# A change to a kernel

A Trainium2 kernel in Tile for eight cores. Each change is traced through the code before it is run; then its result is given, and at the end why.

## The inputs

From the reference program:

~~~python
kernel_name = 'mk_adaln_ffn_d1_seqx_r8_3888e0'
~~~

The reference program's inputs, by name, type and shape, before any split over the cores:

~~~text
x: bfloat16 [8, 128, 256]
cond_2048: bfloat16 [8, 256]
L0_cond_Wq: bfloat16 [128, 128]
L0_cond_Wk: bfloat16 [128, 128]
L0_cond_Wv: bfloat16 [128, 128]
L0_cond_b: bfloat16 [1]
L0_ffn_w_gate: bfloat16 [1024, 256]
L0_ffn_w_up: bfloat16 [1024, 256]
L0_ffn_w_down: bfloat16 [256, 1024]
L0_ffn_ln_weight: bfloat16 [1024]
~~~

## The kernel

This version passes the check below.

~~~python
import math
import concourse.bass as bass
import concourse.tile as tile
from concourse import mybir
from concourse.libnrt import CoreAddress, get_dma_mask_from_physical, logical_to_physical_core_id
BF = mybir.dt.bfloat16
F16 = mybir.dt.float16
F32 = mybir.dt.float32
ALU = mybir.AluOpType
ACT = mybir.ActivationFunctionType
AX = mybir.AxisListType
MAGIC = 1536.0
ALLC = ("core_a", "core_b", "hbm")
GROUPS = [list(range(8))]
SC = 1.0 / math.sqrt(8.0)
def input_shard_spec():
    return {
        "x": (ALLC, None, None),
        "cond_2048": (ALLC, None),
        "L0_ffn_w_gate": (ALLC, None),
        "L0_ffn_w_up": (ALLC, None),
        "L0_ffn_w_down": (None, ALLC),
    }
def kernel(tc: tile.TileContext, ins: dict, outs: list) -> None:
    nc = tc.nc
    out = outs[0]
    ET = mybir.EngineType
    with (
        tc.sbuf_pool(name="sb", bufs=1) as sb,
        tc.sbuf_pool(name="pp", bufs=5) as pp,
        tc.psum_pool(name="ps_t", bufs=1) as ps_t,
        tc.manual_schedule(),
    ):
        def t(shape, dt, name):
            return sb.tile(shape, dt, name=name)
        wk, wq, wv = (t([128, 128], BF, n) for n in ("wk", "wq", "wv"))
        xs = t([128, 256], BF, "xs")
        wg, wu = t([128, 256], BF, "wg"), t([128, 256], BF, "wu")
        wd = t([128, 2, 128], BF, "wd")
        mk = t([128, 2], BF, "mk")
        mrow = t([128, 256], BF, "mrow")
        lnw = t([128, 1024], BF, "lnw")
        every = t([128, 8, 3], F32, "every")
        qg, qud = t([128, 8, 256], BF, "qg"), t([128, 8, 512], BF, "qud")
        qu, qd = qud[:, :, 0:256], qud[:, :, 256:512]
        parts_in = [(r0, r1, t([128, r1 - r0, 256], BF, "in%d" % r0)) for r0, r1 in ((1, 2), (2, 5), (5, 7), (7, 8))]
        nc.sync.dma_start(out=wq[:], in_=ins["L0_cond_Wq"][:, :])
        nc.sync.dma_start(out=wk[:], in_=ins["L0_cond_Wk"][:, :])
        nc.sync.dma_start(out=xs[:], in_=ins["x"][0, :, :])
        nc.sync.dma_start(out=wv[:], in_=ins["L0_cond_Wv"][:, :])
        nc.sync.dma_start(out=mk[:], in_=ins["cond_2048"][0, :].rearrange("(t p) -> p t", p=128))
        nc.sync.dma_start(out=wg[:], in_=ins["L0_ffn_w_gate"][:, :])
        nc.sync.dma_start(out=wu[:], in_=ins["L0_ffn_w_up"][:, :])
        nc.sync.dma_start(out=wd[:], in_=ins["L0_ffn_w_down"][:, :].rearrange("(t p) i -> p t i", p=128))
        for c in range(2):
            f = slice(c * 512, (c + 1) * 512)
            nc.sync.dma_start(out=lnw[:, f], in_=ins["L0_ffn_ln_weight"][f].unsqueeze(0).broadcast_to([128, f.stop - f.start]))
        nc.sync.dma_start(out=mrow[:], in_=ins["cond_2048"][0, :].unsqueeze(0).broadcast_to([128, 256]))
        pid = nc.sync.partition_id()
        onesb = t([128, 512], BF, "onesb")
        ones = t([128, 128], F32, "ones")
        dmy = t([128, 1], F32, "dmy")
        nc.vector.memset(onesb[:], 1.0)
        nc.vector.memset(ones[:], 1.0)
        nc.scalar.activation(dmy[:], ones[:, 0:1], ACT.Exp)
        ident, identh = t([128, 128], BF, "ident"), t([128, 128], F16, "identh")
        nc.gpsimd.affine_select(out=ident[:], in_=onesb[:, 0:128], pattern=[[-1, 128]], compare_op=ALU.is_equal,
                                fill=0.0, base=0, channel_multiplier=1)
        bm, bm0 = t([128, 8], F32, "bm"), t([128, 16], F32, "bm0")
        tok = t([128, 32], BF, "tok")
        nc.gpsimd.memset(tok[:], 0.0)
        bm1, bo = t([128, 16], F32, "bm1"), t([128, 16], BF, "bo")
        nc.gpsimd.affine_select(out=bm0[:], in_=ones[:, 0:16], pattern=[[-8, 16]], compare_op=ALU.is_ge,
                                fill=0.0, base=0, channel_multiplier=1)
        nc.gpsimd.affine_select(out=bm1[:], in_=bm0[:], pattern=[[8, 16]], compare_op=ALU.is_ge,
                                fill=0.0, base=7, channel_multiplier=-1)
        nc.vector.tensor_tensor(bm[:], bm1[:, 0:8], bm1[:, 8:16], ALU.add)
        for _, _, d in parts_in:
            nc.vector.memset(d[:].bitcast(F32), 0.0)
        id127 = t([128, 128], BF, "id127")
        ph_m = t([128, 1], F32, "ph_m")
        nc.gpsimd.memset(ph_m[:], -0.5)
        nc.gpsimd.tensor_copy(bo[:], bm1[:])
        nc.gpsimd.tensor_copy(identh[:], ident[:])
        nc.gpsimd.tensor_scalar(id127[:], ident[:], 127.0, 1.0, ALU.mult, ALU.mult)
        pw_ = ps_t.tile([128, 512], F32, name="warm", tag="d")
        def warm(n, cols=128):
            for _ in range(n):
                nc.tensor.matmul(pw_[:, 0:cols], lhsT=onesb[:, 0:128], rhs=onesb[:, 0:cols], start=True, stop=True)
        yn = t([128, 2, 128], BF, "yn")
        mean = t([128, 3], F32, "mean")
        with tc.collective(replica_groups=GROUPS, shared_outs=[every[:], qg[:], qud[:]] + [d[:] for _, _, d in parts_in], sems=7) as cc:
            with tc.psum_pool(name="ps_s", bufs=2) as ps_s:
                warm(13)
                wkT, wqT, wvT = (t([128, 128], BF, n) for n in ("wkT", "wqT", "wvT"))
                pTq = ps_t.tile([128, 128], BF, name="pTq", tag="c")
                nc.tensor.transpose(pTq[:], wq[:], ident[:])
                nc.vector.tensor_copy(wqT[:], pTq[:])
                warm(2)
                pTk = ps_s.tile([128, 128], BF, name="pTk", tag="ps")
                nc.tensor.transpose(pTk[:], wk[:], ident[:])
                nc.vector.tensor_copy(wkT[:], pTk[:])
                warm(3)
                pK = [ps_t.tile([128, 128], F32, name="pK0", tag="b"), ps_s.tile([128, 128], F32, name="pK1", tag="ps")]
                pQ = ps_t.tile([128, 256], F32, name="pQ", tag="a")
                nc.tensor.matmul(pQ[:], lhsT=wqT[:], rhs=xs[:], start=True, stop=True)
                nc.tensor.matmul(pK[0][:], lhsT=wkT[:], rhs=xs[:, 0:128], start=True, stop=True)
                nc.tensor.matmul(pK[1][:], lhsT=wkT[:], rhs=xs[:, 128:256], start=True, stop=True)
                kT, qT = t([128, 256], BF, "kT"), t([128, 256], BF, "qT")
                km = t([128, 8, 256], BF, "km")
                nc.scalar.activation(qT[:], pQ[:], ACT.Copy)
                nc.vector.tensor_scalar(km[:, 0, 0:128], pK[0][:], bm[:, 0:1], None, ALU.mult)
                nc.scalar.activation(km[:, 0, 128:256], pK[1][:], ACT.Copy, scale=bm[:, 0:1])
                for k in range(2):
                    nc.scalar.activation(kT[:, k * 128 : (k + 1) * 128], pK[k][:], ACT.Copy)
                pTv = ps_t.tile([128, 128], BF, name="pTv", tag="c")
                nc.tensor.transpose(pTv[:], wv[:], ident[:])
                warm(2)
                nc.tensor.matmul(pw_[:, 0:64], lhsT=onesb[0:64, 0:128], rhs=onesb[0:64, 0:64], start=True, stop=True, tile_position=(0, 0))
                pe_tiles, ps_tiles = {}, {}
                def mask_k(eng, u):
                    eng.tensor_scalar(km[:, u, :], kT[:], bm[:, u : u + 1], 1.0, ALU.mult, ALU.mult)
                def s_mm(u):
                    ps = ps_s.tile([128, 2, 2, 256], F32, name="ps", tag="ps")
                    ps_tiles[u] = ps
                    for k in range(2):
                        for r in range(2):
                            nc.tensor.matmul(ps[:, r, k, :], lhsT=km[64 * r : 64 * r + 64, u, k * 128 : (k + 1) * 128],
                                             rhs=qT[64 * r : 64 * r + 64, :], start=True, stop=True, tile_position=(64 * r, 0))
                def s_exp(u):
                    if u == 7:
                        pe_tiles[u] = [t([128, 2, 256], BF, "pe7%d" % r) for r in range(2)]
                        for r in range(2):
                            nc.scalar.activation(pe_tiles[u][r][:], ps_tiles[u][:, r], ACT.Exp, scale=SC)
                    else:
                        pe = pp.tile([128, 2, 2, 256], BF, name="pe")
                        pe_tiles[u] = [pe[:, r] for r in range(2)]
                        nc.scalar.activation(pe[:], ps_tiles[u][:], ACT.Exp, scale=SC)
                va = t([128, 2, 16, 9], BF, "va")
                def s_pv(u, group):
                    if u == group[0]:
                        p = ps_t.tile([128, len(group), 4, 9], F32, name="py%d" % u, tag={0: "a", 5: "c", 6: "b"}[u])
                        py.update({v: (p, i) for i, v in enumerate(group)})
                    p, i = py[u]
                    for r in range(2):
                        for qt in range(2):
                            for k in range(2):
                                nc.tensor.matmul(p[:, i, 2 * qt + r, :],
                                                 lhsT=pe_tiles[u][r][:, k, qt * 128 : (qt + 1) * 128],
                                                 rhs=va[:, k, 8 * r + u, :], start=(k == 0), stop=(k == 1))
                ps0 = [ps_s.tile([128, 2, 512], F32, name="ps", tag="ps")] + [ps_t.tile([128, 256], F32, name="ps0%s" % g, tag=g) for g in "bd"]
                where0 = ((ps0[0][:, 0, 0:256], ps0[0][:, 1, 0:256]), (ps0[1][:], ps0[2][:]))
                for k in range(2):
                    for r in range(2):
                        nc.tensor.matmul(where0[k][r], lhsT=km[64 * r : 64 * r + 64, 0, k * 128 : (k + 1) * 128],
                                         rhs=qT[64 * r : 64 * r + 64, :], start=True, stop=True, tile_position=(64 * r, 0))
                pe = pp.tile([128, 2, 2, 256], BF, name="pe")
                pe_tiles[0] = [pe[:, r] for r in range(2)]
                nc.scalar.activation(pe[:, :, 0, :], ps0[0][:, :, 0:256], ACT.Exp, scale=SC)
                for r in range(2):
                    nc.scalar.activation(pe[:, r, 1, :], where0[1][r], ACT.Exp, scale=SC)
                mask_k(nc.vector, 1)
                nc.vector.tensor_copy(wvT[:], pTv[:])
                s_mm(1)
                s_exp(1)
                mkf = t([128, 2], F32, "mkf")
                nc.gpsimd.tensor_copy(mkf[:], mk[:])
                for k in range(2):
                    nc.gpsimd.tensor_copy(va[:, k, :, 8:9], mk[:, k : k + 1].unsqueeze(2).broadcast_to([128, 16, 1]))
                mask_k(nc.gpsimd, 4)
                mask_k(nc.gpsimd, 5)
                pv = ps_t.tile([128, 2, 128], F32, name="pv", tag="b")
                for k in range(2):
                    nc.tensor.matmul(pv[:, k, :], lhsT=xs[:, k * 128 : (k + 1) * 128], rhs=wvT[:], start=True, stop=True)
                part, parts = t([128, 3], F32, "part"), t([128, 3], F32, "parts")
                nc.vector.tensor_reduce(part[:, 0:1], wg[:], axis=AX.X, op=ALU.add, apply_absolute_value=True)
                mask_k(nc.vector, 2)
                nc.vector.tensor_reduce(part[:, 1:2], wu[:], axis=AX.X, op=ALU.add, apply_absolute_value=True)
                nc.vector.tensor_reduce(part[:, 2:3], wd[:].rearrange("p a b -> p (a b)"), axis=AX.X, op=ALU.add, apply_absolute_value=True)
                mask_k(nc.vector, 3)
                pw = ps_t.tile([128, 768], BF, name="pw", tag="c")
                for i, w in enumerate((wg, wu)):
                    for k in range(2):
                        nc.tensor.transpose(pw[:, i * 256 + k * 128 : i * 256 + (k + 1) * 128], w[:, k * 128 : (k + 1) * 128], ident[:])
                for k in range(2):
                    nc.tensor.transpose(pw[:, 512 + k * 128 : 512 + (k + 1) * 128], wd[:, k, :], ident[:])
                s_mm(2)
                s_exp(2)
                psum_ = ps_t.tile([128, 3], F32, name="psum_", tag="a")
                nc.tensor.matmul(psum_[:], lhsT=ones[:], rhs=part[:], start=True, stop=True)
                nc.vector.tensor_copy(parts[:], psum_[:])
                cc.remote_dma_broadcast_einops(every[:], parts[:], remote_sem=cc.sems[0], repeat="R p f -> S p R f")
                for k in range(2):
                    nc.vector.tensor_scalar(va[:, k, :, 0:8], pv[:, k, :].rearrange("p (h d) -> p h d", d=8), mkf[:, k : k + 1], None, ALU.mult)
                sqk, sqq = t([128, 256], BF, "sqk"), t([128, 256], BF, "sqq")
                nc.gpsimd.tensor_tensor(sqk[:], kT[:], kT[:], ALU.mult)
                nc.vector.tensor_tensor(sqq[:], qT[:], qT[:], ALU.mult)
                mask_k(nc.gpsimd, 6)
                mask_k(nc.gpsimd, 7)
                chk, nbm = t([128, 2], BF, "chk"), t([128, 2], F32, "nbm")
                nc.gpsimd.tensor_tensor(nbm[:], mkf[:], mkf[:], ALU.mult)
                nc.gpsimd.tensor_tensor(nbm[:], nbm[:], mkf[:], ALU.subtract)
                nc.gpsimd.tensor_tensor(nbm[:], nbm[:], nbm[:], ALU.mult)
                nc.gpsimd.tensor_tensor(chk[:, 0:1], nbm[:, 0:1], nbm[:, 1:2], ALU.add)
                nc.gpsimd.tensor_tensor(chk[:, 1:2], mkf[:, 0:1], mkf[:, 1:2], ALU.add)
                cc.wait_inc(cc.sems[0], 16, acquire=[every[:]])
                py = {}
                pw_ = ps_t.tile([128, 512], F32, name="warm", tag="d")
                warm(1, 384)
                tot, thr, nthr = (t([128, 3], F32, n) for n in ("tot", "thr", "nthr"))
                neg, tern = t([128, 768], BF, "neg"), t([128, 768], BF, "tern")
                nc.vector.tensor_reduce(tot[:], every[:].rearrange("p a b -> p b a"), axis=AX.X, op=ALU.add)
                nc.vector.tensor_scalar(mean[:], tot[:], 1.0 / 262144.0, 1e-5, ALU.mult, ALU.max)
                nc.vector.tensor_scalar(nthr[:], mean[:], -0.5, None, ALU.mult)
                nc.vector.tensor_scalar(thr[:], mean[:], 0.5, None, ALU.mult)
                def tern_n(i):
                    s = slice(i * 256, (i + 1) * 256)
                    nc.vector.tensor_scalar(neg[:, s], pw[:, s], nthr[:, i : i + 1], None, ALU.is_lt)
                def tern_s(i):
                    s = slice(i * 256, (i + 1) * 256)
                    nc.vector.scalar_tensor_tensor(tern[:, s], pw[:, s], thr[:, i : i + 1], neg[:, s], ALU.is_gt, ALU.subtract)
                tern_n(0)
                tern_s(0)
                cc.remote_dma_broadcast_einops(qg[:], tern[:, 0:256], remote_sem=cc.sems[1], repeat="R p f -> S p R f")
                ynv = yn[:].rearrange("p q (r j d) -> p j (q r) d", j=8, d=8)
                rc = t([128, 8, 4, 1], F32, "rc")
                GA, GB, GC = range(0, 5), range(5, 6), range(6, 8)
                def norm_r(g):
                    nc.vector.reciprocal(rc[:, g.start : g.stop], py[g.start][0][:, :, :, 8:9])
                def norm_m(g):
                    js = slice(g.start, g.stop)
                    nc.vector.tensor_tensor(ynv[:, js], py[g.start][0][:, :, :, 0:8], rc[:, js].broadcast_to([128, len(g), 4, 8]), ALU.mult)
                s_mm(3)
                s_exp(3)
                s_pv(0, GA)
                warm(1, 128)
                s_mm(4)
                s_exp(4)
                s_pv(1, GA)
                pn = ps_t.tile([16, 2, 256], F32, name="pn", tag="b")
                for i, x in enumerate((sqk, sqq)):
                    nc.tensor.matmul(pn[:, i, :], lhsT=bo[:], rhs=x[:], start=True, stop=True)
                mx, bad = t([16, 2], F32, "mx"), t([16, 1], BF, "bad")
                nc.vector.tensor_reduce(mx[:], pn[:], axis=AX.X, op=ALU.max)
                tern_n(1)
                nc.vector.tensor_scalar(bad[:], mx[:, 0:1], mx[:, 1:2], 32768.0, ALU.mult, ALU.is_gt)
                tern_s(1)
                s_mm(5)
                s_exp(5)
                s_pv(2, GA)
                warm(1, 128)
                s_mm(6)
                s_exp(6)
                s_pv(3, GA)
                pf = ps_t.tile([1, 2], F32, name="pf", tag="b")
                nc.tensor.matmul(pf[:, 0:1], lhsT=onesb[0:16, 0:1], rhs=bad[:], start=True, stop=False)
                nc.tensor.matmul(pf[:, 0:1], lhsT=onesb[:, 0:1], rhs=chk[:, 0:1], start=False, stop=True)
                nc.tensor.matmul(pf[:, 1:2], lhsT=onesb[:, 0:1], rhs=chk[:, 1:2], start=True, stop=True)
                none, fli = t([1, 1], F32, "none"), t([1, 1], mybir.dt.int32, "fli")
                nc.vector.tensor_scalar(none[:], pf[:, 1:2], 0.5, None, ALU.is_lt)
                tern_n(2)
                nc.vector.tensor_scalar(fli[:], pf[:, 0:1], none[:], 0.0, ALU.add, ALU.is_gt)
                tern_s(2)
                cc.remote_dma_broadcast_einops(qud[:], tern[:, 256:768], remote_sem=cc.sems[2], repeat="R p f -> S p R f")
                cc.wait_inc(cc.sems[1], 16, acquire=[qg[:]])
                cc.wait_inc(cc.sems[2], 16, acquire=[qud[:]])
                s_mm(7)
                s_exp(7)
                s_pv(4, GA)
                warm(2, 512)
                warm(1, 256)
                flag = nc.values_load(fli[0:1, 0:1], engines=[ET.PE, ET.Activation, ET.DVE], min_val=0, max_val=1,
                                      skip_runtime_bounds_check_because="the result of a comparison")
                norm_r(GA)
                norm_m(GA)
                s_pv(5, GB)
                norm_r(GB)
                norm_m(GB)
                pyt = ps_t.tile([128, 257], F32, name="pyt", tag="a")
                nc.vector.memset(pyt[:, 256:257], 1e-5)
                s_pv(6, GC)
                def exact():
                    vr = t([128, 2, 16, 9], BF, "vr")
                    nm, mb = t([128, 256], F32, "nm"), t([128, 256], F32, "mb")
                    pv_ = ps_t.tile([128, 2, 128], F32, name="pv_", tag="c")
                    for k in range(2):
                        nc.tensor.matmul(pv_[:, k, :], lhsT=xs[:, k * 128 : (k + 1) * 128], rhs=wvT[:], start=True, stop=True)
                    nc.vector.memset(vr[:], 1.0)
                    for k in range(2):
                        nc.vector.tensor_copy(vr[:, k, :, 0:8], pv_[:, k, :].rearrange("p (h d) -> p h d", d=8))
                    nc.vector.tensor_scalar(nm[:], mrow[:], SC, None, ALU.mult)
                    nc.vector.tensor_scalar(mb[:], mrow[:], -1.0, 1e30, ALU.add, ALU.mult)
                    sm, pr, mm = t([128, 2, 256], F32, "sm"), t([128, 2, 256], BF, "pr"), t([128, 2], F32, "mm")
                    prT, rx, yh = t([128, 2, 2, 128], BF, "prT"), t([128, 2, 1], F32, "rx"), t([128, 2, 8], F32, "yh")
                    for h in range(16):
                        r, u = h // 8, h % 8
                        ps = ps_s.tile([128, 2, 512], F32, name="psx", tag="ps")
                        for q in range(2):
                            nc.tensor.matmul(ps[:, 0, q * 256 : (q + 1) * 256], lhsT=qT[64 * r : 64 * r + 64, q * 128 : (q + 1) * 128],
                                             rhs=km[64 * r : 64 * r + 64, u, :], start=True, stop=True, tile_position=(64 * r, 0))
                        for q in range(2):
                            nc.vector.tensor_tensor(sm[:, q, :], ps[:, 0, q * 256 : (q + 1) * 256], nm[:], ALU.mult)
                            nc.vector.tensor_tensor(sm[:, q, :], sm[:, q, :], mb[:], ALU.add)
                        nc.vector.tensor_reduce(mm[:], sm[:], axis=AX.X, op=ALU.max, negate=True)
                        for q in range(2):
                            nc.scalar.activation(pr[:, q, :], sm[:, q, :], ACT.Exp, bias=mm[:, q : q + 1])
                        pt = ps_t.tile([128, 2, 2, 128], BF, name="pt", tag="c")
                        for q in range(2):
                            for k in range(2):
                                nc.tensor.transpose(pt[:, k, q, :], pr[:, q, k * 128 : (k + 1) * 128], ident[:])
                        nc.vector.tensor_copy(prT[:], pt[:])
                        px = ps[:, 1, 0:18].rearrange("p (q e) -> p q e", e=9)
                        for q in range(2):
                            for k in range(2):
                                nc.tensor.matmul(px[:, q, :], lhsT=prT[:, k, q, :], rhs=vr[:, k, h, :], start=(k == 0), stop=(k == 1))
                        nc.vector.reciprocal(rx[:], px[:, :, 8:9])
                        nc.vector.tensor_tensor(yh[:], px[:, :, 0:8], rx[:].broadcast_to([128, 2, 8]), ALU.mult)
                        nc.scalar.activation(yn[:, :, 8 * h : 8 * h + 8], yh[:], ACT.Copy)
                    nc.scalar.activation(tok[:], ones[:, 0:32], ACT.Copy)
                s_pv(7, GC)
                norm_r(GC)
                norm_m(GC)
                with tc.If(flag != 0, preferred_fallthrough_block=False):
                    exact()
            nc.scalar.activation(dmy[:], ones[:, 0:1], ACT.Silu)
            with tc.psum_pool(name="ps_f", bufs=1, reuse_waits="tile") as ps_f:
                py127 = [ps_f.tile([128, 128], F32, name="py127%d" % q, tag="f%d%d" % (1 + q, q)) for q in range(2)]
                nc.tensor.matmul(pw_[:, 0:32], lhsT=onesb[:, 0:128], rhs=tok[:], start=True, stop=True)
                for p, i in (((pyt[:, 0:128], pyt[:, 128:256]), ident), ([p[:] for p in py127], id127)):
                    for q in range(2):
                        nc.tensor.matmul(p[q], lhsT=yn[:, q, :], rhs=i[:], start=True, stop=True)
                warm(4, 512)
                warm(1, 128)
                am, sx, seen, zero, seen2, seen3 = (t([128, 1], F32, n) for n in ("am", "sx", "seen", "zero", "seen2", "seen3"))
                nc.vector.tensor_reduce(am[:], pyt[:], axis=AX.X, op=ALU.max, apply_absolute_value=True)
                nc.vector.tensor_copy(seen[:, 0:1], py127[0][:, 0:1])
                nc.vector.reciprocal(sx[:], am[:])
                xm = [t([128, 128], F16, "xm%d" % k) for k in range(2)]
                xqT = [t([128, 128], BF, "xqT%d" % k) for k in range(2)]
                pxt = [ps_t.tile([128, 128], F16, name="pxt%d" % k, tag="bc"[k]) for k in range(2)]
                nc.vector.tensor_scalar(xm[0][:], py127[0][:], sx[:], MAGIC, ALU.mult, ALU.add)
                nc.scalar.activation(xm[1][:], py127[1][:], ACT.Copy, scale=sx[:], bias=MAGIC)
                for k in range(2):
                    nc.tensor.transpose(pxt[k][:], xm[k][:], identh[:])
                warm(1, 128)
                for k in range(2):
                    nc.vector.tensor_scalar(xqT[k][:], pxt[k][:], MAGIC, None, ALU.subtract)
                ag, aue, raue, epsa, md = (t([128, 1], F32, n) for n in ("ag", "aue", "raue", "epsa", "md"))
                nc.gpsimd.tensor_scalar(ag[:], am[:], mean[:, 0:1], 1.0 / 127.0, ALU.mult, ALU.mult)
                nc.gpsimd.tensor_scalar(aue[:], am[:], mean[:, 1:2], 1e5, ALU.mult, ALU.mult)
                nc.scalar.activation(seen3[:], ag[:], ACT.Copy)
                nc.vector.reciprocal(raue[:], aue[:])
                nc.gpsimd.tensor_scalar(epsa[:], raue[:], raue[:], 1e-6, ALU.mult, ALU.mult)
                nc.gpsimd.tensor_scalar(md[:], mean[:, 2:3], 1.0 / 127e5, 1.0, ALU.mult, ALU.mult)
                si, hp, sq = (t([128, 1024], BF, n) for n in ("si", "hp", "sq"))
                hl = t([128, 1025], BF, "hl")
                ss = t([128, 2], F32, "ss")
                C = [slice(c * 256, (c + 1) * 256) for c in range(4)]
                pgu = {}
                where = {(0, 0): (ps_t, "a"), (0, 1): (ps_t, "c"), (3, 0): (ps_t, "b"), (3, 1): (ps_t, "a")}
                for pair in (((0, 0),), ((1, 0),), ((0, 1),), ((1, 1),), ((2, 0),), ((3, 0),), ((2, 1),), ((3, 1),)):
                    for c, w in pair:
                        pool, tag = where.get((c, w), (ps_f, "f%d%d" % (c, w)))
                        pgu[c, w] = pool.tile([128, 256], F32, name="pgu%d%d" % (c, w), tag=tag)
                    for k in range(2):
                        for c, w in pair:
                            nc.tensor.matmul(pgu[c, w][:].rearrange("p (a b) -> p a b", b=128), lhsT=xqT[k][:],
                                             rhs=(qg, qu)[w][:, 2 * c : 2 * c + 2, k * 128 : (k + 1) * 128], start=(k == 0), stop=(k == 1))
                def silu(c):
                    nc.scalar.activation(si[:, C[c]], pgu[c, 0][:], ACT.Silu, scale=ag[:])
                def hprod(c):
                    nc.vector.tensor_tensor(hp[:, C[c]], si[:, C[c]], pgu[c, 1][:], ALU.mult)
                def square(c):
                    h = slice(c * 512, (c + 1) * 512)
                    nc.scalar.activation(sq[:, h], hp[:, h], ACT.Square, scale=1.0 / (32.0 * 127e5), accum_out=ss[:, c : c + 1])
                def hln(c, eng):
                    eng.tensor_tensor(hl[:, C[c]], hp[:, C[c]], lnw[:, C[c]], ALU.mult)
                for c in range(4):
                    silu(c)
                hprod(0)
                hprod(1)
                hln(1, nc.gpsimd)
                square(0)
                hln(0, nc.vector)
                hprod(2)
                hln(2, nc.gpsimd)
                nc.gpsimd.memset(zero[:], 0.0)
                hprod(3)
                square(1)
                nc.vector.tensor_reduce(hl[:, 1024:1025], hl[:, 0:512], axis=AX.X, op=ALU.max, apply_absolute_value=True)
                hln(3, nc.vector)
                v0, v, lim, lmd, limc = (t([128, 1], F32, n) for n in ("v0", "v", "lim", "lmd", "limc"))
                nc.gpsimd.tensor_tensor(v0[:], ss[:, 0:1], epsa[:], ALU.add)
                nc.gpsimd.tensor_tensor(v[:], v0[:], ss[:, 1:2], ALU.add)
                nc.gpsimd.tensor_tensor(lim[:], v[:], ph_m[:], ALU.pow)
                nc.gpsimd.tensor_tensor(lmd[:], lim[:], md[:], ALU.mult)
                nc.gpsimd.memset(parts[:], 0.0)
                nc.gpsimd.memset(tern[:, 0:768:256], 0.0)
                am2, ram, dq, sh, od = (t([128, 1], F32, n) for n in ("am2", "ram", "dq", "sh", "od"))
                nc.vector.tensor_copy(seen2[:], zero[:])
                nc.vector.tensor_reduce(am2[:], hl[:, 512:1025], axis=AX.X, op=ALU.max, apply_absolute_value=True)
                nc.vector.reciprocal(ram[:], am2[:])
                nc.vector.tensor_copy(limc[:], lim[:])
                nc.vector.tensor_scalar(sh[:], ram[:], 127.0, lim[:], ALU.mult, ALU.min)
                hm = [t([128, 256], F16, "hm%d" % c) for c in range(4)]
                hqT = [t([128, 256], BF, "hqT%d" % c) for c in range(4)]
                hq0 = [t([128, 128], BF, "hq0%d" % o) for o in range(2)]
                phT = [ps_t.tile([128, 256], F16, name="ph0", tag="c")]
                phT += [ps_f.tile([128, 256], F16, name="ph%d" % c, tag="f%d%d" % k) for c, k in ((1, (1, 0)), (2, (1, 1)), (3, (2, 0)))]
                warm(8, 512)
                for c in range(3):
                    nc.vector.tensor_scalar(hm[c][:], hl[:, C[c]], sh[:], MAGIC, ALU.mult, ALU.add)
                nc.scalar.activation(hm[3][:], hl[:, C[3]], ACT.Copy, scale=sh[:], bias=MAGIC)
                for c in (0, 1, 3, 2):
                    for o in range(2):
                        nc.tensor.transpose(phT[c][:, o * 128 : (o + 1) * 128], hm[c][:, o * 128 : (o + 1) * 128], identh[:])
                for o in range(2):
                    nc.vector.tensor_scalar(hq0[o][:], phT[0][:, o * 128 : (o + 1) * 128], MAGIC, None, ALU.subtract)
                nc.vector.tensor_scalar(hqT[1][:], phT[1][:], MAGIC, None, ALU.subtract)
                nc.vector.reciprocal(dq[:], sh[:])
                nc.vector.tensor_scalar(hqT[2][:], phT[2][:], MAGIC, None, ALU.subtract)
                nc.vector.tensor_tensor(od[:], dq[:], lmd[:], ALU.mult)
                nc.scalar.activation(hqT[3][:], phT[3][:], ACT.Copy, bias=-MAGIC)
                res = t([128, 256], BF, "res")
                po = [ps_t.tile([128, 128], F32, name="po%d" % hf, tag="bd"[hf]) for hf in range(2)]
                for hf, rs in ((0, (0,)), (1, (0,)), (0, (1,)), (1, (1,)), (0, (2, 3)), (1, (2, 3)), (0, (6, 7, 4, 5)), (1, (6, 7, 4, 5))):
                    for r in rs:
                        nc.tensor.matmul(po[hf][:], lhsT=hq0[r][:] if r < 2 else hqT[r // 2][:, (r % 2) * 128 : (r % 2 + 1) * 128],
                                         rhs=qd[:, r, hf * 128 : (hf + 1) * 128], start=(r == 0), stop=(r == 5))
                for hf in range(2):
                    s = slice(hf * 128, (hf + 1) * 128)
                    nc.vector.scalar_tensor_tensor(res[:, s], po[hf][:], od[:], xs[:, s], ALU.mult, ALU.add)
            for arm in tc.SwitchCoreId([ET.Pool]):
                rank = arm.logical % 8
                peers = [logical_to_physical_core_id(arm.logical - rank + r, arm.node_id_4) for r in range(8)]
                masks = [get_dma_mask_from_physical(p, peers[0]) for p in peers]
                if rank:
                    to = CoreAddress.from_physical(peers[0])
                    r0, dst, sem = next((r0, d, m) for (r0, r1, d), m in zip(parts_in, cc.sems[3:]) if r0 <= rank < r1)
                    for s in (slice(0, 256),) if rank >= 6 else (slice(0, 128), slice(128, 256)):
                        cc.remote_dma(dst[:, rank - r0, s], res[:, s], remote_sem=sem,
                                      pid=to.pnc, routing_id=to.rid, dma_engine_mask=masks[rank])
                else:
                    for (r0, r1, d), sem in zip(parts_in, cc.sems[3:]):
                        cc.wait_inc(sem, sum((1 if r >= 6 else 2) * masks[r].bit_count() for r in range(r0, r1)), acquire=[d[:]])
        nc.sync.dma_start(out=out[0, :, :], in_=res[:])
        with tc.If(pid == 0):
            for r0, r1, d in parts_in:
                nc.sync.dma_start(out=out[r0:r1, :, :].rearrange("b c t -> c b t"), in_=d[:])
~~~

## The check

Each version is built for the chip and then run in the instruction-level simulator with its race detector on. The run must end, and the outputs must be finite and agree with the reference within bounds. A version can fail by a data race, a semaphore race, a deadlock, NaN or inf, wrong values, a read of memory that it has not written, or a refusal by the build. The simulator fills memory that was never written with NaN and refuses most reads of bytes that still belong to an earlier tile. Tile gives a tile its slot at its first write; tiles of one tag take their slots in the order in which the code first writes them, while other ready work may be reordered; a deadlock over slots is found when the kernel is built. The race detector takes semaphore waits and drains, with what follows from them, as order. Queue order serves between TensorE's matmuls and transposes, except in the row-tile case below; on another engine it does not order a compute instruction's write after an earlier compute instruction's read, whatever the distance. It also counts as data races, when nothing orders them, two engines on one PSUM bank and 32-partition quadrant, reads included; two matmuls from different row tiles of one tiling mode into one bank and quadrant; and two Pool instructions in which different Q7 cores both read or both write the same 16 partitions, the cores being counted from each operand's start partition. A wait on an engine's compute instruction covers its earlier compute instructions. Most reads of SBUF or PSUM bytes last written under another tensor's name are refused, padding included.

## Change 1, to the kernel above

~~~diff
--- before.py
+++ after.py
@@ -389,10 +389,9 @@
                 square(1)
                 nc.vector.tensor_reduce(hl[:, 1024:1025], hl[:, 0:512], axis=AX.X, op=ALU.max, apply_absolute_value=True)
                 hln(3, nc.vector)
-                v0, v, lim, lmd, limc = (t([128, 1], F32, n) for n in ("v0", "v", "lim", "lmd", "limc"))
+                v0, lim, lmd, limc = (t([128, 1], F32, n) for n in ("v0", "lim", "lmd", "limc"))
                 nc.gpsimd.tensor_tensor(v0[:], ss[:, 0:1], epsa[:], ALU.add)
-                nc.gpsimd.tensor_tensor(v[:], v0[:], ss[:, 1:2], ALU.add)
-                nc.gpsimd.tensor_tensor(lim[:], v[:], ph_m[:], ALU.pow)
+                nc.gpsimd.scalar_tensor_tensor(lim[:], ss[:, 1:2], v0[:], ph_m[:], ALU.add, ALU.pow)
                 nc.gpsimd.tensor_tensor(lmd[:], lim[:], md[:], ALU.mult)
                 nc.gpsimd.memset(parts[:], 0.0)
                 nc.gpsimd.memset(tern[:, 0:768:256], 0.0)
~~~

### Trace

1. The diff has one hunk, in the tail of the layer-norm statistics.
- The name list loses `v`. Its [128, 1] F32 tile in pool `sb` disappears, and `v0`, `lim`, `lmd`, `limc` stay.
- Two Pool `tensor_tensor` calls, `v = v0 + ss[:, 1:2]` and `lim = v pow ph_m`, become one `nc.gpsimd.scalar_tensor_tensor(lim[:], ss[:, 1:2], v0[:], ph_m[:], ALU.add, ALU.pow)`.
- No PSUM bank, explicit semaphore, tag or loop index is touched.

2. Does anything still read `v`? The later Pool line is `nc.gpsimd.tensor_tensor(lmd[:], lim[:], md[:], ALU.mult)`. The DVE readers are `limc` and `sh`, and both take `lim`. The `v` in `py.update({v: (p, i) ...})` is a comprehension variable of its own. No printed line needs the removed tile.

3. Does the argument order give the same formula? The kernel's own use is `scalar_tensor_tensor(res[:, s], po[hf][:], od[:], xs[:, s], ALU.mult, ALU.add)`, meaning (po * od) + xs. Also `tern` is (pw > thr) - neg. So the form is (in0 op0 scalar) op1 in1.
The new line is therefore (ss1 + v0) pow ph_m, with `ph_m` memset to -0.5. The old line had `v` as base and `ph_m` as exponent. Base and exponent have not swapped. The sum v0 + ss1 commutes, so a single fp32 add gives the same value.

4. Could the base be zero or negative, giving inf? `ss` columns are sums of squares, and `epsa` is raue * raue * 1e-6. `aue` is `am * mean * 1e5`, where `mean` is at least 1e-5 and `am` at least 1e-5 through `nc.vector.memset(pyt[:, 256:257], 1e-5)`. All terms are nonnegative and `epsa` positive, exactly as the old pair saw them. The range does not change.

5. Who writes each operand before the read?
- `ss[:, 1:2]` is the `accum_out` of `square(1)`, on ScalarE, issued above.
- `v0` is the preceding Pool instruction.
- `ph_m` is `nc.gpsimd.memset(ph_m[:], -0.5)` near the start.
All 128 rows are written, under those names. The padding of the tiles is not read.

6. Is the new same-engine read ordered? `v0` is written by Pool and read as a pointer scalar by the next Pool instruction. Tile tracks the access and supplies the semaphore. A precedent in shape is `epsa` with `raue[:]` as pointer scalar, though DVE writes that one. Both operands start at partition 0, so each Q7 core handles its own 16 partitions in each instruction. No two cores share a group.
The ScalarE dependency formerly on `v` sits now on `lim`: one wait for ScalarE and one for Pool, the same pair of sources the removed add had.

7. Do the DVE observers still cover what they covered? `nc.vector.tensor_copy(seen2[:], zero[:])` follows Pool's memset of `zero`, which stands before `v0` and is unmoved. `nc.vector.tensor_copy(limc[:], lim[:])` waits for the producer of `lim`, now the fused instruction, and `sh` reads it afterwards. `lmd` has its own reader, `od`. Pool merely completes one instruction fewer, and Tile derives the counts from the trace. No cycle is added: `lim` needs only ScalarE and Pool results, and neither `square(1)` nor `hprod(3)` needs `lim`.

8. Is the instruction legal on Pool? The operands are all SBUF F32, [128, 1], at partition 0, so the rule that GpSimd cannot touch PSUM is kept. There is one pointer scalar, so the shared-dtype rule is met. The F32 output leaves no low-precision complaint.
Pool already runs `tensor_tensor` with `ALU.pow` and `tensor_scalar` with pointer scalars in this kernel. Every other `scalar_tensor_tensor` is on `nc.vector`, though. The Trainium skill says the compiler back end compares start partitions of that instruction's SBUF inputs; here they are all 0. It does not say whether Pool has a handler for it, nor whether `pow` is accepted there as the second op. This stays open: no printed line closes it.

9. Space falls by one small tile. The later memsets of `parts` and of `tern[:, 0:768:256]` keep their place.

10. Weighing: formula, operands, order, observers and memory all close. The riskiest new access is the pointer read of `v0[:]` immediately after its Pool write; its tracked dependency closes it. The one remaining risk is a build refusal of a three-operand instruction on Pool, which no printed line establishes. The forecast is a pass, with that refusal as the likeliest alternative.

Verdict before the run: it passes the check (chance of passing: 62 in 100).

### Result

The version was refused by the build.

~~~text
ValueError: I-935: Engine Pool is invalid for TensorScalarPtr instruction. Must be DVE. A scalar_tensor_tensor runs only on the Vector engine (DVE), and the compiler refuses the program. Use nc.vector.scalar_tensor_tensor
~~~

## Trying a fix

Step 8 left this open: the build rejects `scalar_tensor_tensor` on engine Pool and allows it only on DVE. Since `ph_m` is constant -0.5, Pool's `tensor_scalar` with pointer scalar `v0[:]` and that immediate keeps the fusion, without moving `pow` to an engine where nothing printed uses it.

~~~diff
--- before.py
+++ after.py
@@ -392,5 +392,5 @@
                 v0, lim, lmd, limc = (t([128, 1], F32, n) for n in ("v0", "lim", "lmd", "limc"))
                 nc.gpsimd.tensor_tensor(v0[:], ss[:, 0:1], epsa[:], ALU.add)
-                nc.gpsimd.scalar_tensor_tensor(lim[:], ss[:, 1:2], v0[:], ph_m[:], ALU.add, ALU.pow)
+                nc.gpsimd.tensor_scalar(lim[:], ss[:, 1:2], v0[:], -0.5, ALU.add, ALU.pow)
                 nc.gpsimd.tensor_tensor(lmd[:], lim[:], md[:], ALU.mult)
                 nc.gpsimd.memset(parts[:], 0.0)
~~~

Pool already runs `tensor_scalar` with one pointer scalar and one immediate, as in `aue`, so the refused form is gone. The value stays (ss1 + v0) pow -0.5, and the waits on ScalarE and Pool stay. `ph_m` is written but no longer read, which is harmless. The new risk is `pow` as second operation of this form, printed nowhere else; a pass is likelier. Chance of passing: 80 in 100.

The patched version was refused by the build.

~~~text
AssertionError: tensor_scalar on nc.gpsimd: op0=add and op1=pow must each be one of bypass, add, subtract, mult, max, min, is_equal, is_gt, is_ge, is_le, is_lt, the Pool engine's TENSOR_SCALAR op set (neuron-cc: NCC_IXCG966 "Instruction engine check failed (Pool)"; a bit-vector op pair is a Vector-engine-only form there, NCC_IBIR766). not_equal and the bit-vector ops run on nc.vector.tensor_scalar; divide, pow, mod and abs_max on neither engine's tensor_scalar
~~~

### A second try, on top of the first

The first fault is gone, but the first patch fell short: it carried `pow` into a form that rejects it. The message names op0=add and op1=pow: Pool's TENSOR_SCALAR set includes add and lacks pow, and neither engine's `tensor_scalar` takes pow. Change 1 had set this off by fusing the second add with the power. The form that the kernel above passed with is Pool `tensor_tensor` with `ph_m` as exponent. A repair has to return pow to that form and save the instruction elsewhere. The two adds can share one `tensor_scalar`: (ss0 + epsa) + ss1, with `epsa[:]` and `ss[:, 1:2]` as pointer scalars, both F32. That leaves two Pool instructions and no tile `v`, as change 1 intended. No other printed `tensor_scalar` uses pow.

~~~diff
--- before.py
+++ after.py
@@ -391,6 +391,6 @@
                 hln(3, nc.vector)
                 v0, lim, lmd, limc = (t([128, 1], F32, n) for n in ("v0", "lim", "lmd", "limc"))
-                nc.gpsimd.tensor_tensor(v0[:], ss[:, 0:1], epsa[:], ALU.add)
-                nc.gpsimd.tensor_scalar(lim[:], ss[:, 1:2], v0[:], -0.5, ALU.add, ALU.pow)
+                nc.gpsimd.tensor_scalar(v0[:], ss[:, 0:1], epsa[:], ss[:, 1:2], ALU.add, ALU.add)
+                nc.gpsimd.tensor_tensor(lim[:], v0[:], ph_m[:], ALU.pow)
                 nc.gpsimd.tensor_tensor(lmd[:], lim[:], md[:], ALU.mult)
                 nc.gpsimd.memset(parts[:], 0.0)
~~~

Both operations of the fused add are in the printed Pool set, and pow returns to the form that passed. The order of the sums is unchanged. `v0` now waits for `square(1)`, which needs nothing from it, so no cycle arises. The new risk is two pointer scalars in one Pool instruction, which no printed line shows; their shared dtype F32 meets the rule, so a pass is expected. Chance of passing: 91 in 100.

The patched version passed the check.

The pass confirms that the build takes the two pointer scalars and that order and values hold; the patched version was not run on a chip. The patch cures the fault and keeps the removal of `v` and the saved Pool instruction. It gives up fusing the add with the power, and the first add, which needed only `ss[:, 0:1]` and `epsa`, can no longer run before `square(1)` ends. No other printed line needs mending.

## Why change 1 failed

One rule of the build refused change 1, and its message gives it: the fused three-operand form is for DVE alone. A second rule refused the first try: a `tensor_scalar` cannot raise to a power on Pool or on DVE. Operand shapes, dtypes and memory play no part in either. Before the change Pool did each add and the power as a `tensor_tensor`, and both uses of the three-operand form, the one writing `tern` and the one writing `res`, stood on `nc.vector`.

The trace in hindsight. Step 8 reached the right place and left it open: it noted that every other `scalar_tensor_tensor` is on `nc.vector`. Step 10 called that the one remaining risk and still forecast a pass at 62. Pool's `tensor_tensor` with `ALU.pow` and its `tensor_scalar` with pointer scalars are different instructions from the fused one, so they support it little. The engine split was a warning, not proof; the rule itself is the build's.

Step 8 also asked whether `pow` would be accepted as a second op. The first try carried the same question to another form, with a forecast of 80: it rested on Pool's `tensor_scalar` with one pointer scalar and one immediate, named `pow` as the new risk, and the build refused it.

No message contradicts the formula, order and observer checks of steps 2 to 7, but no program was built for the version that they describe. The patched version reads `v0[:]` as a tensor and not as a pointer scalar, so its pass does not test step 6's access.

To carry over. When a change fuses operations, check the engine's acceptance of the new instruction and of each op within that instruction: the build takes `scalar_tensor_tensor` on DVE only, and Pool takes `pow` in `tensor_tensor`, while `tensor_scalar` takes it on neither Pool nor DVE.
